# Re-timing of the GRU steps of layer 1 against the matmul units on the tensor, scalar and vector engines

A Trainium2 kernel in raw Bass, reviewed for correctness before it was run.

## The reference

~~~python
import numpy as np
import jax
import jax.numpy as jnp
def _softmax(x, axis=-1):
    return jax.nn.softmax(x, axis=axis)
def _gelu(x):
    return jax.nn.gelu(x, approximate=True)
def _silu(x):
    return jax.nn.silu(x)
def _sigmoid(x):
    return jax.nn.sigmoid(x)
def _layernorm(x, axis=-1, eps=1e-05):
    m = jnp.mean(x, axis=axis, keepdims=True)
    v = jnp.var(x, axis=axis, keepdims=True)
    return (x - m) / jnp.sqrt(v + eps)
def _scatter_add(tgt, idx, src, axis=0):
    return tgt.at[idx].add(src)
def _segment_sum(src, seg, n):
    return jax.ops.segment_sum(src, seg, n)
kernel_name = 'mk_adj_resnorm_d2_adj_r2_b7542e'
def setup_inputs(seed: int=0):
    np.random.seed(seed)
    _w = jnp.asarray
    def _rec_inputs():
        import jax
        import jax.numpy as jnp
        _gk = jax.random.key(seed)
        x = -0.000929 + 1 * jax.random.normal(jax.random.fold_in(_gk, 1), (8192, 128), jnp.float32)
        _w = (1.0 + jnp.arange(8192, dtype=jnp.float32)) ** (-0.5)
        _w = _w / _w.mean()
        _pij = jnp.clip(0.000488281 * _w[:, None] * _w[None, :], 0.0, 1.0)
        _a = jax.random.uniform(jax.random.fold_in(_gk, 2), (8192, 8192)) < _pij
        _a = jnp.logical_or(_a, jnp.eye(8192, dtype=bool))
        _af = _a.astype(jnp.float32)
        _af = _af * jax.random.uniform(jax.random.fold_in(_gk, 3), (8192, 8192), jnp.float32, 0.05, 1)
        adj = _af
        return (x, adj)
    x, adj = _rec_inputs()
    def _L0_gnn_setup():
        import jax, jax.numpy as jnp
        import numpy as np
        EPS = 1e-06
        key = jax.random.key(seed)
        k1, k2, k3 = jax.random.split(key, 3)
        N, F_IN, F_OUT = (4096, 128, 128)
        x = jax.random.normal(k1, (N, F_IN), dtype=jnp.float32)
        adj = jax.random.uniform(k2, (N, N), dtype=jnp.float32)
        stdv = 1.0 / np.sqrt(F_OUT)
        weight = jax.random.uniform(k3, (F_IN, F_OUT), dtype=jnp.float32, minval=-stdv, maxval=stdv)
        return {'x': x, 'adj': adj, 'weight': weight}
    _L0_gnn_all = _L0_gnn_setup()
    _L0_gnn_in = {k: v for k, v in _L0_gnn_all.items() if k in ('weight',)}
    del _L0_gnn_all
    def _L1_gnn_setup():
        import jax, jax.numpy as jnp
        import numpy as np
        N, DIM = (8192, 128)
        def _gru_cell(x, h, W_ih, W_hh, b_ih, b_hh):
            gi = x @ W_ih.T + b_ih
            gh = h @ W_hh.T + b_hh
            i_r, i_z, i_n = jnp.split(gi, 3, axis=-1)
            h_r, h_z, h_n = jnp.split(gh, 3, axis=-1)
            r = jax.nn.sigmoid(i_r + h_r)
            z = jax.nn.sigmoid(i_z + h_z)
            n = jnp.tanh(i_n + r * h_n)
            return (1.0 - z) * n + z * h
        key = jax.random.key(seed)
        ks = jax.random.split(key, 8)
        states = jax.random.normal(ks[0], (N, DIM), dtype=jnp.float32)
        adj = jax.random.uniform(ks[1], (N, N), dtype=jnp.float32)
        s = 1.0 / np.sqrt(DIM)
        W_msg = jax.random.uniform(ks[2], (DIM, DIM), minval=-s, maxval=s, dtype=jnp.float32)
        b_msg = jax.random.uniform(ks[3], (DIM,), minval=-s, maxval=s, dtype=jnp.float32)
        W_ih = jax.random.uniform(ks[4], (3 * DIM, DIM), minval=-s, maxval=s, dtype=jnp.float32)
        W_hh = jax.random.uniform(ks[5], (3 * DIM, DIM), minval=-s, maxval=s, dtype=jnp.float32)
        b_ih = jax.random.uniform(ks[6], (3 * DIM,), minval=-s, maxval=s, dtype=jnp.float32)
        b_hh = jax.random.uniform(ks[7], (3 * DIM,), minval=-s, maxval=s, dtype=jnp.float32)
        return {'states': states, 'adj': adj, 'W_msg': W_msg, 'b_msg': b_msg, 'W_ih': W_ih, 'W_hh': W_hh, 'b_ih': b_ih, 'b_hh': b_hh}
    _L1_gnn_all = _L1_gnn_setup()
    _L1_gnn_in = {k: v for k, v in _L1_gnn_all.items() if k in ('W_msg', 'b_msg', 'W_ih', 'W_hh', 'b_ih', 'b_hh')}
    del _L1_gnn_all
    return {'x': x, 'adj': adj, 'L0_gnn_weight': _L0_gnn_in['weight'], 'L1_gnn_W_msg': _L1_gnn_in['W_msg'], 'L1_gnn_b_msg': _L1_gnn_in['b_msg'], 'L1_gnn_W_ih': _L1_gnn_in['W_ih'], 'L1_gnn_W_hh': _L1_gnn_in['W_hh'], 'L1_gnn_b_ih': _L1_gnn_in['b_ih'], 'L1_gnn_b_hh': _L1_gnn_in['b_hh']}
def reference(x, adj, L0_gnn_weight, L1_gnn_W_msg, L1_gnn_b_msg, L1_gnn_W_ih, L1_gnn_W_hh, L1_gnn_b_ih, L1_gnn_b_hh):
    import jax
    import jax.numpy as jnp
    def _L0_gnn_ref(x, adj, weight):
        import jax, jax.numpy as jnp
        import numpy as np
        EPS = 1e-06
        N = adj.shape[0]
        a_tilde = adj + jnp.eye(N, dtype=adj.dtype)
        d_inv_sqrt = jax.lax.rsqrt(jnp.sum(adj, axis=1) + EPS)
        adj_norm = d_inv_sqrt[:, None] * a_tilde * d_inv_sqrt[None, :]
        support = x @ weight
        return adj_norm @ support
    def _L1_gnn_ref(states, adj, W_msg, b_msg, W_ih, W_hh, b_ih, b_hh):
        import jax, jax.numpy as jnp
        import numpy as np
        N, DIM = (8192, 128)
        def _gru_cell(x, h, W_ih, W_hh, b_ih, b_hh):
            gi = x @ W_ih.T + b_ih
            gh = h @ W_hh.T + b_hh
            i_r, i_z, i_n = jnp.split(gi, 3, axis=-1)
            h_r, h_z, h_n = jnp.split(gh, 3, axis=-1)
            r = jax.nn.sigmoid(i_r + h_r)
            z = jax.nn.sigmoid(i_z + h_z)
            n = jnp.tanh(i_n + r * h_n)
            return (1.0 - z) * n + z * h
        agg = adj @ states
        msg = jax.nn.relu(agg @ W_msg.T + b_msg)
        return _gru_cell(msg, states, W_ih, W_hh, b_ih, b_hh)
    x = _layernorm(x + _L0_gnn_ref(x, adj, L0_gnn_weight), axis=-1)
    x = _layernorm(x + _L1_gnn_ref(x, adj, L1_gnn_W_msg, L1_gnn_b_msg, L1_gnn_W_ih, L1_gnn_W_hh, L1_gnn_b_ih, L1_gnn_b_hh), axis=-1)
    return x
_drawn_inputs = setup_inputs
def setup_inputs(seed=0):
    import zlib
    import numpy as np
    out = dict(_drawn_inputs(seed))
    spreads = {}
    factors = {'L1_gnn_b_msg': 8.0, 'L1_gnn_b_ih': 3.22, 'L1_gnn_b_hh': 5.087}
    for name, (base, spread) in spreads.items():
        noise = np.random.default_rng([zlib.crc32(name.encode()), seed]).standard_normal(out[name].shape)
        drawn = base * np.exp(spread * noise) if base else spread * noise
        out[name] = jnp.asarray(drawn.astype(out[name].dtype))
    for name, factor in factors.items():
        out[name] = (out[name] * factor).astype(out[name].dtype)
    return out
~~~

## The kernel before

This version passed the check below.

Parts that the change does not touch are left out, as marked.

~~~python
import concourse.bass as bass
from concourse import mybir
from contextlib import ExitStack
class Tally:
    def __init__(self, eng, name, start=0):
        self.eng = eng
        self.reg = eng.alloc_register(name)
        eng.reg_mov(self.reg, start)
    def now(self):
        return self.eng.snap(self.reg)
    def add(self, n):
        self.eng.reg_add(self.reg, self.reg, n)
class Chain:
    def __init__(self, eng, sem, name):
        self.eng, self.sem, self.tally, self.k, self.base = eng, sem, Tally(eng, name), 0, None
    def begin(self):
        self.k, self.base = 0, self.tally.now()
    def link(self, ins, wait=None):
        ins.then_inc(self.sem, 1)
        self.k += 1
        if wait:
            wait(self.eng, self.sem, self.base + self.k)
# ... lines 23 to 26 left out
def gnn_resnorm_kernel(nc, adj_blocks, x_t, x, w0, wmsg_t, b_msg, wih_t, whh_t, b_ih, b_hh, out):
    f32, f32r = mybir.dt.float32, mybir.dt.float32r
    ALU, ACT = mybir.AluOpType, mybir.ActivationFunctionType
    D = 128
    N = x.shape[0]
    W = 1024
    NP = N // W
    NU = W // 128
    NS = NU // 2
    HALF = 512
    NB = HALF // 128
    RING1 = NP * (NP - 1)
    PROD1 = NP * (NP + 1) // 2
    LN_EPS, DEG_EPS = 1e-5, 1e-6
    BIAS = NU
# ... lines 42 to 44 left out
    with ctx:
        def sb(name, shape, dt=f32, at=ctx):
            return at.enter_context(nc.sbuf_tensor(name, shape, dt))
        def sem(name):
            return ctx.enter_context(nc.semaphore(name))
# ... lines 50 to 75 left out
        NW = len(weights)
# ... lines 77 to 92 left out
        bank = [ctx.enter_context(nc.psum_tensor(f"bank{i}", [128, HALF], f32)) for i in range(8)]
# ... lines 94 to 139 left out
        def part1(steps):
            return {q: s for q, s in steps.items() if q < NU}
        def part2(steps):
            return {q - NU: s for q, s in steps.items() if q >= NU}
        def tail(*epilogues):
            return [step for steps in epilogues for q in sorted(steps) for step in steps[q]]
        block = ctx.enter_context(nc.Block())
        @block.sync
# ... lines 148 to 207 left out
        def _(pe):
# ... lines 209 to 239 left out
                else:
                    if lower:
                        ring_product(0)
                    degrees()
                product1(c + P, diag, diag_in, P * 16 + 16)
                blocks1.add(P + 1)
            pe.wait_ge(consts, 2)
            pe.wait_ge(zeroed, 4)
            pe.wait_ge(weights_in, NW * 16)
            pe.matmul(acc0[0][:, 0:128], zeros[0:1, 0:128], zeros[0:1, 0:128], start=True, stop=True)\
              .then_inc(prod_done, BIAS)
            def support(P, s, first=False):
                pe.wait_ge(xt_in[s], P * 8 + (16 - 8 * s))
                if not first:
                    pe.wait_ge(supp_ready, P - 1)
                for b in range(NU):
                    mm = pe.matmul(supp[s][b // NB][:, (b % NB) * D:(b % NB + 1) * D],
                                   xt[:, s, b * 128:(b + 1) * 128], w0_s[:, :], start=True, stop=True)
                mm.then_inc(supp_done, 1)
            support(0, 0, True)
            support(1, 1, True)
            with pe.Fori(1, NP // 2) as i:
                support(i * 2, 0)
                support(i * 2 + 1, 1)
            panel1(0, 0)
            panel1(1, 1)
            with pe.Fori(2, NP) as P:
                panel1(P, 2)
            units = Tally(pe, "pe_units")
            def multiply(layers, begin, freed=None, steps={}):
                u = units.now()
                for q in range(NU):
                    pe.wait_ge(lo_ready, u + (q + 1))
                    for l in layers:
                        for h in range(2):
                            first = begin and q == 0
                            if first and freed:
                                freed(l, h)
                            cols = slice(h * HALF, (h + 1) * HALF)
                            acc = (acc0, acc1)[l][h][:, :]
                            pe.matmul(acc, f_parts[:, q % 4, 1, l, :], a_hi[:, q % 4, cols],
                                      start=first, stop=False, skip_group_check=True)
                            pe.matmul(acc, f_parts[:, q % 4, 1, l, :], a_lo[:, q % 4, cols],
                                      start=False, stop=False, skip_group_check=True)
                            pe.matmul(acc, f_parts[:, q % 4, 0, l, :], a_hi[:, q % 4, cols],
                                      start=False, stop=True, skip_group_check=True).then_inc(done[l][h], 1)
                    for step in steps.get(q, ()):
                        step()
                units.add(NU)
            def turn(h, p):
                pe.wait_ge(tall_ready[h], p + 1)
                if not isinstance(p, int) or p:
                    pe.wait_ge(turned_used[h], p)
                for b in range(NB):
                    t = pe.transpose(tr[h][:, b * 128:(b + 1) * 128], tall[:, h, b * 128:(b + 1) * 128], ident[:, :])
                t.then_inc(turned[h], 1)
            pe.wait_ge(feat0_ready, 2 * NP)
            turn(0, 0)
            turn(1, 0)
            pe.wait_ge(part_ready, 2 * NP)
            multiply((0, 1), True)
            with pe.Fori(0, NP - 2) as i:
                def freed2(l, h):
                    if l == 0:
                        pe.wait_ge(tall_ready[h], i + 2)
                    else:
                        pe.wait_ge(kept[h], i + 1)
                multiply((0, 1), True, freed2, {0: [lambda: turn(0, i + 1), lambda: turn(1, i + 1)]})
                with pe.Fori(0, i + 1) as k:
                    multiply((0, 1), False)
            def x1_step(h, p):
                pe.wait_ge(x1_ready, p * 2 + (h + 1))
                if h == 1:
                    pe.wait_ge(x1t_ready, p * 2 + 1)
                for b in range(NB):
                    t = pe.transpose(p_tr[:, b * 128:(b + 1) * 128], xin[:, h * NB + b, :], ident[:, :])
                t.then_inc(x1t_done, 1)
            def msg_step(P, h, p):
                wait_alone(pe, agg_ready[h], p + 1)
                pe.matmul(p_msg[:, :], wmsg_s[:, :], part[:, bass.ds(P * W + h * HALF, HALF)], start=True, stop=True)\
                  .then_inc(msg_done, 1)
            def gates_step(h, p):
                pe.wait_ge(msg_ready, p * 2 + (h + 1))
                pe.wait_ge(x1t_ready, p * 2 + (h + 1))
                if h == 1:
                    pe.wait_ge(npre_ready, p * 2 + 1)
                m, s = msgt[:, h, :], x1t[:, h, :]
                for g, bank_g in ((0, p_r), (1, p_z)):
                    pe.matmul(bank_g[:, :], wih_s[:, g * D:(g + 1) * D], m, start=True, stop=False)
                    pe.matmul(bank_g[:, :], whh_s[:, g * D:(g + 1) * D], s, start=False, stop=True)
                pe.matmul(p_in[:, :], wih_s[:, 2 * D:3 * D], m, start=True, stop=True)
                pe.matmul(p_hn[:, :], whh_s[:, 2 * D:3 * D], s, start=True, stop=True).then_inc(gates_done, 1)
            def rows_step(h, p):
                pe.wait_ge(sum_ready, p * 2 + (h + 1))
                pe.wait_ge((x1t_ready, msg_ready)[h], p * 2 + 2)
                for b in range(NB):
                    t = pe.transpose(p_rows[h][:, b * 128:(b + 1) * 128], tall[:, h, b * 128:(b + 1) * 128], ident[:, :])
                t.then_inc(rows_done, 1)
            def gru_steps(P, p):
                return {0: [lambda: x1_step(0, p), lambda: msg_step(P, 0, p)],
                        2: [lambda: gates_step(0, p), lambda: x1_step(1, p), lambda: msg_step(P, 1, p)],
                        4: [lambda: gates_step(1, p)], 6: [lambda: rows_step(0, p)], 9: [lambda: rows_step(1, p)]}
            def freed3(p):
                return lambda l, h: pe.wait_ge(agg_ready[h], p + 1)
            multiply((1,), True, lambda l, h: pe.wait_ge(kept[h], NP - 1),
                     {0: [lambda: turn(0, NP - 1)], 1: [lambda: turn(1, NP - 1)]})
            with pe.Fori(0, NP - 1) as k:
                multiply((1,), False)
            for h in range(2):
                pe.wait_ge(turned_used[h], NP)
            multiply((1,), True, freed3(0), part1(gru_steps(NP - 1, 0)))
            multiply((1,), True, freed3(1), part2(gru_steps(NP - 1, 0)))
            multiply((1,), False, None, part1(gru_steps(0, 1)))
            multiply((1,), False, None, part2(gru_steps(0, 1)))
            with pe.Fori(0, NP - 4) as k:
                multiply((1,), False)
            with pe.Fori(0, NP - 4) as i:
                steps = gru_steps(NP - 2 - i, i + 2)
                multiply((1,), True, freed3(i + 2), part1(steps))
                multiply((1,), False, None, part2(steps))
                with pe.Fori(0, NP - 4 - i) as k:
                    multiply((1,), False)
            multiply((1,), True, freed3(NP - 2), part1(gru_steps(2, NP - 2)))
            multiply((1,), False, None, part2(gru_steps(2, NP - 2)))
            for step in tail(gru_steps(1, NP - 1)):
                step()
        @block.scalar
        def _(act):
            blocks1 = Tally(act, "act_blocks1")
            for dst, src in weights:
                act.dma_start(dst, src).then_inc(weights_in, 16)
            def stage1(c, T):
                for q in range(NU):
                    act.wait_ge(prod_done, c * NU + (q - 4 + 1 + BIAS))
                    act.activation(feat_stage[:, q % 4, :], feat[:, bass.ds(T * NU + q, 1), 0, :]
                                   .rearrange("p o f -> p (o f)"), ACT.Copy).then_inc(staged, 1)
            def panel1(P, lower):
                c = blocks1.now()
                if lower:
                    act.wait_ge(feat0_ready, P * 2)
                    with act.Fori(0, P) as t:
                        stage1(c + t, t)
                act.wait_ge(feat0_ready, P * 2 + 2)
                stage1(c + P, P)
                act.wait_ge(prod_done, (c + P) * NU + (NU + BIAS))
                for h in range(2):
                    act.activation(part[:, bass.ds(P * W + h * HALF, HALF)], acc0[h][:, :], ACT.Copy)\
                       .then_inc(part_ready, 1)
                blocks1.add(P + 1)
            with act.Fori(0, NP // 2) as i:
                for s in range(2):
                    act.wait_ge(supp_done, i * 2 + (s + 1))
                    for h in range(2):
                        ins = act.activation(feat[:, bass.ds(i * (2 * NU) + (s * NU + h * NB), NB), 1, :],
                                             supp[s][h][:, :].rearrange("p (b f) -> p b f", b=NB), ACT.Copy)
                    ins.then_inc(supp_ready, 1)
            panel1(0, False)
            with act.Fori(1, NP) as P:
                panel1(P, True)
            units = Tally(act, "act_units", NU)
            def split_hi(T, sweep, first=False, steps={}):
                u = 0 if first else units.now()
                for q in range(NU):
                    if q % 2 == 0:
                        act.wait_ge(ring_in[q // 2], u * 2 + (RING1 + 1) * 16)
                    if q >= 4 or not first:
                        act.wait_ge(done[1][1], u + (q - 4 + 1))
                    act.activation(a_hi[:, q % 4, :], ring[:, q // 2, q % 2, :], ACT.Copy)
                    to = f_parts[:, q % 4, 1, :, :] if sweep == 2 else f_parts[:, q % 4, :, 1, :]
                    act.activation(to, feat[:, bass.ds(T * NU + q, 1), :, :]
                                   .rearrange("p o l f -> p (o l) f"), ACT.Copy).then_inc(hi_ready, 1)
                    for step in steps.get(q, ()):
                        step(u)
                if not first:
                    units.add(NU)
            def keep(P, h, p):
                def step(u):
                    act.wait_ge(done[1][h], u)
                    act.wait_ge(tall_ready[h], p + 1)
                    act.activation(part[:, bass.ds(P * W + h * HALF, HALF)], acc1[h][:, :], ACT.Copy)\
                       .then_inc(kept[h], 1)
                return step
            act.wait_ge(prod_done, PROD1 * NU + BIAS)
            act.wait_ge(feat1_ready, 2)
            split_hi(NP - 1, 2, first=True)
            with act.Fori(0, NP - 2) as i:
                split_hi(NP - 1, 2, steps={2: [keep(NP - 2 - i, 0, i + 1), keep(NP - 2 - i, 1, i + 1)]})
                act.wait_ge(feat1_ready, i * 2 + 4)
                with act.Fori(0, i + 1) as k:
                    split_hi(NP - 2 - k, 2)
            def x1t_step(h, p):
                def step(u):
                    act.wait_ge(x1t_done, p * 2 + (h + 1))
                    act.activation(x1t[:, h, :], p_tr[:, :], ACT.Copy).then_inc(x1t_ready, 1)
                    act.wait_ge(msg_done, p * 2 + (h + 1))
                    act.activation(msgt[:, h, :], p_msg[:, :], ACT.Relu, bias=bmsg_s[:, 0:1]).then_inc(msg_ready, 1)
                return step
            def rz_step(h, p):
                def step(u):
                    act.wait_ge(gates_done, p * 2 + (h + 1))
                    act.activation(gr[:, h, :], p_r[:, :], ACT.Sigmoid, bias=brz[:, 0:1])
                    act.activation(gz[:, h, :], p_z[:, :], ACT.Sigmoid, bias=brz[:, 1:2], scale=-1.0)\
                       .then_inc(rz_ready, 1)
                return step
            def n_step(h, p):
                def step(u):
                    act.wait_ge(npre_ready, p * 2 + (h + 1))
                    act.activation(gn[:, h, :], gn[:, h, :], ACT.Tanh, bias=bih_s[:, 2:3]).then_inc(n_ready, 1)
                return step
            def gru_steps(p):
                return {3: [x1t_step(0, p)], 5: [rz_step(0, p)], 6: [x1t_step(1, p)], 7: [n_step(0, p)],
                        8: [rz_step(1, p)], 10: [n_step(1, p)]}
            def round_step(T):
                def step(u):
                    act.activation(rounded.bitcast(f32r), feat[:, bass.ds(T * NU, NU), 1, :], ACT.Copy)\
                       .then_inc(x1_rounded, 1)
                return step
            def keep_hi_step(T, n):
                def step(u):
                    wait_alone(act, x1_lo_kept, n + 1)
                    act.activation(feat[:, bass.ds(T * NU, NU), 1, :], rounded, ACT.Copy).then_inc(x1_hi_kept, 1)
                return step
            round_step(NP - 1)(None)
            keep_hi_step(NP - 1, 0)(None)
            act.wait_ge(x1_hi_kept, 1)
            split_hi(NP - 1, 3, steps={2: [keep(0, 0, NP - 1), keep(0, 1, NP - 1)], 3: [round_step(NP - 2)],
                                       6: [keep_hi_step(NP - 2, 1)]})
            act.wait_ge(feat1_ready, 2 * NP)
            with act.Fori(0, NP - 2) as k:
                wait_alone(act, x1_hi_kept, k + 2)
                split_hi(NP - 2 - k, 3, steps={3: [round_step(NP - 3 - k)], 6: [keep_hi_step(NP - 3 - k, k + 2)]})
            act.wait_ge(x1_hi_kept, NP)
            split_hi(0, 3)
            split_hi(0, 3, steps=part1(gru_steps(0)))
            split_hi(NP - 2, 3, steps=part2(gru_steps(0)))
            split_hi(NP - 3, 3, steps=part1(gru_steps(1)))
            split_hi(NP - 4, 3, steps=part2(gru_steps(1)))
            with act.Fori(0, NP - 4) as k:
                split_hi(NP - 5 - k, 3)
            with act.Fori(0, NP - 4) as i:
                split_hi(NP - 3 - i, 3, steps=part1(gru_steps(i + 2)))
                split_hi(NP - 4 - i, 3, steps=part2(gru_steps(i + 2)))
                with act.Fori(i, NP - 4) as k:
                    split_hi(NP - 5 - k, 3)
            split_hi(1, 3, steps=part1(gru_steps(NP - 2)))
            split_hi(0, 3, steps=part2(gru_steps(NP - 2)))
            for step in tail(gru_steps(NP - 1)):
                step(None)
        @block.vector
        def _(dve):
            chain = Chain(dve, dve_chain, "dve_chain_at")
            dve.memset(zeros[:, :], 0.0)
            dve.memset(ones[:, :], 1.0).then_inc(zeroed, 2)
            dve.memset(eps_ln[:, :, :], LN_EPS).then_inc(zeroed, 1)
            dve.wait_ge(weights_in, NW * 16)
            dve.tensor_tensor(brz[:, 0:1], bih_s[:, 0:1], bhh_s[:, 0:1], ALU.add)
            dve.scalar_tensor_tensor(brz[:, 1:2], bih_s[:, 1:2], -1.0, bhh_s[:, 1:2], ALU.mult, ALU.subtract)\
               .then_inc(zeroed, 1)
            cs = colsum[:, :, :].rearrange("p u c -> p (u c)")
            def add_up(tile, sem_done, first=False):
                t = tile.rearrange("p u c -> p (u c)")
                if first:
                    dve.tensor_copy(cs, t).then_inc(sem_done, 1)
                else:
                    dve.tensor_tensor(cs, cs, t, ALU.add).then_inc(sem_done, 1)
            dve.memset(mhalf[:, :, :], -0.5).then_inc(sum_done, NS)
            def ring_sum(n, s, first=False):
                dve.wait_ge(ring_in[s], n * 16 + 16)
                if not first:
                    dve.wait_ge(sum_done, n * NS + (NS + s))
                add_up(ring[:, s], sum_done, first=first)
            def sums(n, blocks, diag_sums=None):
                with dve.Fori(0, blocks) as k:
                    if diag_sums is not None:
                        dve.wait_ge(dsum_done, diag_sums)
                    for s in range(NS):
                        ring_sum(n + k, s)
            def diag_sums(P, value):
                for s in range(NS):
                    dve.wait_ge(diag_in[s], P * 16 + 16)
                    if s == 0:
                        dve.wait_ge(sum_done, value)
                    else:
                        dve.wait_ge(dsum_done, P * NS + s)
                    add_up(diag[:, s], dsum_done)
            def start_sums(P):
                for s in range(2, NS):
                    ring_sum(P * (NP - 1), s)
            def end_sums(P, last=False):
                dve.wait_ge(sum_done, P * ((NP - 1) * NS) + NP * NS)
                dve.wait_ge(dsum_done, P * NS + NS)
                dve.tensor_tensor(csum[:, :], colsum[:, 0, :], colsum[:, 1, :], ALU.add).then_inc(csum_ready, 1)
                if not last:
                    dve.wait_ge(csum_ready, P + 1)
                    ring_sum(P * (NP - 1) + (NP - 1), 0, first=True)
                dve.wait_ge(deg_done, P + 1)
                dve.tensor_scalar(deg[:, :, 0], p_deg[:, 0:NU], DEG_EPS, None, ALU.add).then_inc(deg_ready, 1)
                if not last:
                    ring_sum(P * (NP - 1) + (NP - 1), 1)
                wait_alone(dve, dinv_ready, P + 1)
                for h in range(2):
                    t0 = P * NU + h * NB
                    dve.tensor_tensor(feat[:, bass.ds(t0, NB), 0, :], feat[:, bass.ds(t0, NB), 1, :],
                                      dinv[:, bass.ds(t0, NB), :].to_broadcast([128, NB, D]), ALU.mult)\
                       .then_inc(feat0_ready, 1)
            ring_sum(0, 0, first=True)
            ring_sum(0, 1)
            with dve.Fori(0, 2) as P:
                start_sums(P)
                sums(P * (NP - 1) + 1, NP - 2)
                diag_sums(P, P * ((NP - 1) * NS) + NP * NS)
                end_sums(P)
# ... lines 552 to 580 left out
                for b in range(NB):
                    last = dve.bn_stats(stats[:, h, b, :], rows(b))
                chain.link(last, wait_alone)
                for b in range(NB):
                    last = dve.bn_aggr(mv[:, h, b, :], stats[:, h, b, :])
                last.then_inc(var_ready, 1)
            def normalize(h, rows, to, at):
                dve.wait_ge(rstd_ready, at)
                for b in range(NB):
                    last = dve.tensor_scalar(to(b), rows(b), mv[:, h, b, 0:1], rstd[:, h, b, :],
                                             ALU.subtract, ALU.mult)
                return last
            def tall_step(P, h, p):
                def step(u):
                    wait_alone(dve, done[0][h], u)
                    dve.tensor_tensor(tall[:, h, :], part[:, bass.ds(P * W + h * HALF, HALF)], acc0[h][:, :],
                                      ALU.add).then_inc(tall_ready[h], 1)
                return step
            def rows_step(P, h, p):
                def step(u):
                    t0 = P * NU + h * NB
                    yh = y[:, h, :, :]
                    dve.wait_ge(turned[h], p + 1)
                    ins = dve.tensor_tensor(yh, feat[:, bass.ds(t0, NB), 0, :],
                                            tr[h][:, :].rearrange("p (b f) -> p b f", b=NB), ALU.add)
                    chain.link(ins)
                    ins = dve.tensor_tensor(yh, yh, dinv[:, bass.ds(t0, NB), :].to_broadcast([128, NB, D]), ALU.mult)
                    ins.then_inc(turned_used[h], 1)
                    dve.wait_ge(turned_used[h], p + 1)
                    dve.wait_ge(xin_in, p * 16 + 16)
                    chain.link(dve.tensor_tensor(yh, yh, xin[:, h * NB:(h + 1) * NB, :], ALU.add))
                    norm_stats(h, lambda b: y[:, h, b, :])
                return step
            def x1_step(P, h, p):
                def step(u):
                    t0 = P * NU + h * NB
                    normalize(h, lambda b: y[:, h, b, :],
                              lambda b: feat[:, bass.ds(t0 + b, 1), 1, :].rearrange("p o f -> p (o f)"),
                              p * 2 + (h + 1)).then_inc(feat1_ready, 1)
                return step
            def layer0_steps(P, p):
                return {2: [tall_step(P, 0, p), tall_step(P, 1, p)], 4: [rows_step(P, 0, p)],
                        5: [rows_step(P, 1, p), x1_step(P, 0, p)], 6: [x1_step(P, 1, p)]}
            dve.wait_ge(feat0_ready, 2 * NP)
            chain.begin()
            for h in range(2):
                dve.wait_ge(part_ready, 2 * NP)
                cols = slice((NP - 1) * W + h * HALF, (NP - 1) * W + (h + 1) * HALF)
                ins = dve.tensor_copy(tall[:, h, :], part[:, cols])
                ins.then_inc(tall_ready[h], 1)
                dve.wait_ge(tall_ready[h], 1)
                chain.link(dve.memset(part[:, cols], 0.0))
            for h in range(2):
                rows_step(NP - 1, h, 0)(0)
                x1_step(NP - 1, h, 0)(0)
            chain.end()
            dve.wait_ge(feat1_ready, 2)
            split_lo(NP - 1, 2, first=True)
            with dve.Fori(0, NP - 2) as i:
                split_lo(NP - 1, 2, steps=layer0_steps(NP - 2 - i, i + 1))
                wait_alone(dve, feat1_ready, i * 2 + 4)
                with dve.Fori(0, i + 1) as k:
                    split_lo(NP - 2 - k, 2)
            def agg_step(P, h):
                def step(u):
                    wait_alone(dve, done[1][h], u)
                    half = part[:, bass.ds(P * W + h * HALF, HALF)]
                    dve.tensor_tensor(half, half, acc1[h][:, :], ALU.add).then_inc(agg_ready[h], 1)
                return step
            def npre_step(h, p):
                def step(u):
                    n = gn[:, h, :]
                    dve.wait_ge(rz_ready, p * 2 + (h + 1))
                    chain.link(dve.scalar_tensor_tensor(n, p_hn[:, :], bhh_s[:, 2:3], gr[:, h, :], ALU.add, ALU.mult))
                    dve.tensor_tensor(n, n, p_in[:, :], ALU.add).then_inc(npre_ready, 1)
                return step
            def sum_step(h, p):
                def step(u):
                    t = tall[:, h, :]
                    dve.wait_ge(x1t_ready, p * 2 + (h + 1))
                    dve.wait_ge(n_ready, p * 2 + (h + 1))
                    chain.link(dve.tensor_tensor(t, x1t[:, h, :], gn[:, h, :], ALU.subtract))
                    chain.link(dve.tensor_tensor(t, t, gz[:, h, :], ALU.mult))
                    dve.scalar_tensor_tensor(t, x1t[:, h, :], 2.0, t, ALU.mult, ALU.subtract).then_inc(sum_ready, 1)
                return step
            def new_row(h, b):
                return p_rows[h][:, b * 128:(b + 1) * 128]
            def out_stats_step(h, p):
                def step(u):
                    dve.wait_ge(rows_done, p * 2 + (h + 1))
                    norm_stats(h, lambda b: new_row(h, b))
                return step
            def out_step(h, p):
                def step(u):
                    normalize(h, lambda b: new_row(h, b), lambda b: y[:, h, b, :], p * 2 + (2 * NP + h + 1))\
                        .then_inc(rows_used, 1)
                return step
            def agg_steps(P):
                return {1: [agg_step(P, 0), agg_step(P, 1)]}
            def gru_steps(p):
                return {5: [npre_step(0, p)], 7: [sum_step(0, p)],
                        8: [npre_step(1, p)], 10: [sum_step(1, p), out_stats_step(0, p)], 11: [out_step(0, p)],
                        12: [out_stats_step(1, p)], 13: [out_step(1, p)]}
            def keep_lo_step(T, n):
                def step(u):
                    wait_alone(dve, x1_rounded, n + 1)
                    dve.tensor_tensor(feat[:, bass.ds(T * NU, NU), 0, :], feat[:, bass.ds(T * NU, NU), 1, :],
                                      rounded, ALU.subtract).then_inc(x1_lo_kept, 1)
                return step
            keep_lo_step(NP - 1, 0)(None)
            steps = layer0_steps(0, NP - 1)
            steps[4] = [keep_lo_step(NP - 2, 1)] + steps[4]
            split_lo(NP - 1, 3, steps=steps)
            dve.wait_ge(feat1_ready, 2 * NP)
            with dve.Fori(0, NP - 2) as k:
                split_lo(NP - 2 - k, 3, steps={4: [keep_lo_step(NP - 3 - k, k + 2)]})
            split_lo(0, 3)
            split_lo(0, 3, steps=agg_steps(NP - 1) | part1(gru_steps(0)))
            split_lo(NP - 2, 3, steps=agg_steps(0) | part2(gru_steps(0)))
            split_lo(NP - 3, 3, steps=part1(gru_steps(1)))
            split_lo(NP - 4, 3, steps=part2(gru_steps(1)))
            with dve.Fori(0, NP - 4) as k:
                split_lo(NP - 5 - k, 3)
            with dve.Fori(0, NP - 4) as i:
                split_lo(NP - 3 - i, 3, steps=agg_steps(NP - 2 - i) | part1(gru_steps(i + 2)))
                split_lo(NP - 4 - i, 3, steps=part2(gru_steps(i + 2)))
                with dve.Fori(i, NP - 4) as k:
                    split_lo(NP - 5 - k, 3)
            split_lo(1, 3, steps=agg_steps(2) | part1(gru_steps(NP - 2)))
            split_lo(0, 3, steps=part2(gru_steps(NP - 2)))
            u = units.now()
            chain.begin()
            for step in tail(agg_steps(1), gru_steps(NP - 1)):
                step(u)
            chain.end()
        @block.gpsimd
        def _(pool):
            pool.memset(ident[:, :], 0.0).then_inc(consts, 0 + 1)
            pool.wait_ge(consts, 1)
            pool.affine_select(out=ident[:, :], in_=ident[:, :], compare_op=ALU.not_equal, fill=1.0,
                               base=0, pattern=[[-1, 128]], channel_multiplier=1).then_inc(consts, 1)
            pool.wait_ge(zeroed, 4)
            pool.wait_ge(sum_done, NS)
            def load_xt(P, s):
                pool.dma_start(xt[:, s, :], x_t[:, bass.ds(P * W, W)]).then_inc(xt_in[s], 16)
            load_xt(0, 0)
            load_xt(1, 1)
            with pool.Fori(1, NP // 2) as i:
                for s in range(2):
                    wait_alone(pool, supp_done, i * 2 + (s - 1))
                    load_xt(i * 2 + s, s)
            with pool.Fori(0, NP) as P:
                pool.wait_ge(deg_ready, P + 1)
                pool.tensor_tensor(dinv[:, bass.ds(P * NU, NU), :], deg[:, :, :], mhalf[:, :, :], ALU.pow)\
                    .then_inc(dinv_ready, 1)
            def deviation(h, at):
                pool.wait_ge(var_ready, at)
                pool.tensor_tensor(var[:, h, :, :], mv[:, h, :, 1:2], eps_ln[:, 0:NB, :], ALU.add).then_inc(veps_ready, 1)
                pool.wait_ge(veps_ready, at)
                pool.tensor_tensor(rstd[:, h, :, :], var[:, h, :, :], mhalf[:, 0:NB, :], ALU.pow).then_inc(rstd_ready, 1)
            with pool.Fori(0, NP) as p:
                pool.dma_start(xin[:, :, :], x_rows[:, bass.ds((NP - 1 - p) * NU, NU), :]).then_inc(xin_in, 16)
                for h in range(2):
                    deviation(h, p * 2 + (h + 1))
            pool.wait_ge(x1_hi_kept, NP)
            def layer1(P, p):
                for h in range(2):
                    t0 = P * NU + h * NB
                    pool.tensor_tensor(xin[:, h * NB:(h + 1) * NB, :], feat[:, bass.ds(t0, NB), 0, :],
                                       feat[:, bass.ds(t0, NB), 1, :], ALU.add).then_inc(x1_ready, 1)
                for h in range(2):
                    deviation(h, p * 2 + (2 * NP + h + 1))
                    pool.wait_ge(rows_used, p * 2 + (h + 1))
                    pool.dma_start(out_rows[:, bass.ds(P * NU + h * NB, NB), :], y[:, h, :, :])\
                        .then_inc(stored[h], 16)
                for h in range(2):
                    wait_alone(pool, stored[h], p * 16 + 16)
            layer1(NP - 1, 0)
            layer1(0, 1)
            with pool.Fori(0, NP - 2) as i:
                layer1(NP - 2 - i, i + 2)
def kernel(x, adj, L0_gnn_weight, L1_gnn_W_msg, L1_gnn_b_msg, L1_gnn_W_ih, L1_gnn_W_hh, L1_gnn_b_ih, L1_gnn_b_hh):
    import numpy as np
    import concourse.bacc as bacc
    from concourse.bass_utils import run_bass_kernel_spmd
    W, NP, D = 1024, 8, 128
    a = np.asarray(adj).reshape(NP, W, NP, 4, 2, 128).transpose(0, 2, 3, 5, 4, 1)
    blocks = np.empty((NP * NP, 4, 128, 2, W), a.dtype)
    for P in range(NP):
        for k in range(NP):
            blocks[P * NP + k] = a[P, (P - k) % NP]
    c = np.ascontiguousarray
    arrays = {
        "adj_blocks": blocks,
        "x_t": c(np.asarray(x).T),
        "x": c(np.asarray(x)),
        "w0": c(np.asarray(L0_gnn_weight)),
        "wmsg_t": c(np.asarray(L1_gnn_W_msg).T),
        "b_msg": c(np.asarray(L1_gnn_b_msg).reshape(1, D).T),
        "wih_t": c(np.asarray(L1_gnn_W_ih).T),
        "whh_t": c(np.asarray(L1_gnn_W_hh).T),
        "b_ih": c(np.asarray(L1_gnn_b_ih).reshape(3, D).T),
        "b_hh": c(np.asarray(L1_gnn_b_hh).reshape(3, D).T),
    }
    nc = bacc.Bacc("TRN2", target_bir_lowering=False, num_devices=1)
    aps = {n: nc.dram_tensor(n, v.shape, mybir.dt.from_np(v.dtype), kind="ExternalInput").ap()
           for n, v in arrays.items()}
    out = nc.dram_tensor("out", (NP * W, D), mybir.dt.float32, kind="ExternalOutput").ap()
    gnn_resnorm_kernel(nc, **aps, out=out)
    return run_bass_kernel_spmd(nc, [arrays], core_ids=[0]).results[0]["out"]
~~~

## The change

The GRU of each finished panel but the last is spread over sixteen later matmul units (two adjacency blocks), and each engine runs its GRU steps at fixed unit numbers. The change moves the gate matmuls, second-half transposes and message matmuls one unit earlier on the tensor engine. It packs the scalar and vector steps more tightly behind them and spreads the output statistics and normalisation over later units. The aim is a shorter dependent chain with fewer stalls, with the same arithmetic and the same order of GRU steps on every engine.

~~~diff
--- before.py
+++ after.py
@@ -336,10 +336,10 @@
                     t = pe.transpose(p_rows[h][:, b * 128:(b + 1) * 128], tall[:, h, b * 128:(b + 1) * 128], ident[:, :])
                 t.then_inc(rows_done, 1)
             def gru_steps(P, p):
                 return {0: [lambda: x1_step(0, p), lambda: msg_step(P, 0, p)],
-                        2: [lambda: gates_step(0, p), lambda: x1_step(1, p), lambda: msg_step(P, 1, p)],
-                        4: [lambda: gates_step(1, p)], 6: [lambda: rows_step(0, p)], 9: [lambda: rows_step(1, p)]}
+                        1: [lambda: gates_step(0, p), lambda: x1_step(1, p), lambda: msg_step(P, 1, p)],
+                        3: [lambda: gates_step(1, p)], 6: [lambda: rows_step(0, p)], 9: [lambda: rows_step(1, p)]}
             def freed3(p):
                 return lambda l, h: pe.wait_ge(agg_ready[h], p + 1)
             multiply((1,), True, lambda l, h: pe.wait_ge(kept[h], NP - 1),
                      {0: [lambda: turn(0, NP - 1)], 1: [lambda: turn(1, NP - 1)]})
@@ -446,10 +446,10 @@
                     act.wait_ge(npre_ready, p * 2 + (h + 1))
                     act.activation(gn[:, h, :], gn[:, h, :], ACT.Tanh, bias=bih_s[:, 2:3]).then_inc(n_ready, 1)
                 return step
             def gru_steps(p):
-                return {3: [x1t_step(0, p)], 5: [rz_step(0, p)], 6: [x1t_step(1, p)], 7: [n_step(0, p)],
-                        8: [rz_step(1, p)], 10: [n_step(1, p)]}
+                return {3: [x1t_step(0, p)], 4: [rz_step(0, p)], 5: [x1t_step(1, p)], 6: [n_step(0, p)],
+                        7: [rz_step(1, p)], 8: [n_step(1, p)]}
             def round_step(T):
                 def step(u):
                     act.activation(rounded.bitcast(f32r), feat[:, bass.ds(T * NU, NU), 1, :], ACT.Copy)\
                        .then_inc(x1_rounded, 1)
@@ -677,11 +677,11 @@
                 return step
             def agg_steps(P):
                 return {1: [agg_step(P, 0), agg_step(P, 1)]}
             def gru_steps(p):
-                return {5: [npre_step(0, p)], 7: [sum_step(0, p)],
-                        8: [npre_step(1, p)], 10: [sum_step(1, p), out_stats_step(0, p)], 11: [out_step(0, p)],
-                        12: [out_stats_step(1, p)], 13: [out_step(1, p)]}
+                return {5: [npre_step(0, p)], 6: [sum_step(0, p)],
+                        7: [npre_step(1, p)], 8: [sum_step(1, p)], 10: [out_stats_step(0, p)], 11: [out_step(0, p)],
+                        13: [out_stats_step(1, p)], 14: [out_step(1, p)]}
             def keep_lo_step(T, n):
                 def step(u):
                     wait_alone(dve, x1_rounded, n + 1)
                     dve.tensor_tensor(feat[:, bass.ds(T * NU, NU), 0, :], feat[:, bass.ds(T * NU, NU), 1, :],
~~~

## The check

The check is the build for the chip, then a run in the instruction-level simulator with its race detector on. The run must end, and the outputs must be finite and agree with the reference within bounds. The ways it can end:

A. it passes
B. a data race: two accesses to the same memory (SBUF, PSUM or DRAM) that nothing orders, a PSUM bank conflict among them
C. a semaphore race: a wait that different increments can meet, or an increment or clear that is not ordered with a wait and can change what the wait sees
D. deadlock or hang: instructions wait on each other for ever, whether the build finds the cycle, the simulator stops, or the run times out
E. NaN or inf turns up in an output or on the way
F. wrong values: finite, but they differ from the reference by more than the check allows
G. a read of memory that was never written or still holds another tile's data, or an access out of bounds
H. the build refuses the kernel: no space, an operand or instruction that the hardware rules do not allow, or a check of the builder such as low-precision accumulation
I. the chip stops the program with an error

## The review, before the run

The change edits only the unit keys. Flattened in key order, each engine's step list is the same before and after.
- PE: x1(0), msg(0), gates(0), x1(1), msg(1), gates(1), rows(0), rows(1).
- ACT: x1t(0), rz(0), x1t(1), n(0), rz(1), n(1).
- DVE: npre(0), sum(0), npre(1), sum(1), then stats and out for each half.

`tail(...)` therefore emits the same epilogue. Two things that can break are a cycle through the unit waits, and a hazard that was ordered only by a unit wait.

**Deadlock (highest risk).** Write M[q], H[q] and L[q] for unit q on PE, ACT and DVE. H[q] waits for `done[1][1]` at `u + (q - 4 + 1)`, which is M[q-4]. M[q] waits for `lo_ready`, which is L[q]. L[q] follows H[q].
- gates(0) after M[1] needs x1t(0), which sits after H[3]. H[3] needs only the previous block. x1t(0) needs PE's unit-0 steps, and msg(0) needs `agg_ready` from DVE after L[1]. Closed.
- rz(0) after H[4] needs M[0] and gates(0). Closed.
- x1t(1) after H[5] needs M[1], plus x1(1) and msg(1), which PE issues in unit 1. Closed.
- gates(1) after M[3] needs x1t(1) after H[5], and npre(0) after L[5]. H[5] needs only M[1]. npre(0) needs rz(0). Closed. With gates(1) after M[3], ACT may run as far as H[7].
- n(0) after H[6] needs M[2] and npre(0). sum(0) after L[6] needs n(0). Closed.
- rz(1) after H[7] needs M[3] and gates(1). npre(1) after L[7] needs rz(1). Closed.
- n(1) after H[8] needs M[4] and npre(1). sum(1) after L[8] needs n(1). Closed.
- rows(0) after M[6] needs sum(0) after L[6]. rows(1) after M[9] needs sum(1) after L[8]. Closed.
- out_stats(0) after L[10] needs rows(0), and H[10] needs only M[6]. out_stats(1) after L[13] needs rows(1) after M[9], and H[13] needs M[9]. Closed.

The tightest case is p = 0. There M[8] opens a new accumulation and waits `freed3(1)`, which is `agg_ready` = 2. That comes from DVE after L[9], behind sum(1). L[9] needs M[5] through H[9], and the aggregate step needs M[7]. Neither needs M[8], so this closes.

At p = 1, M[16] is followed by x1(0), which waits on Pool. Pool needs out(1) after L[14], which needs M[10]. This closes.

**PSUM.**
- msg(1) overwrites `p_msg` with no wait of its own on ACT's read. gates(0) still precedes it in the same list and waits `msg_ready, p * 2 + (h + 1)`.
- x1(1) waits `x1t_ready, p * 2 + 1` before rewriting `p_tr`.
- gates(1) waits `npre_ready`, which follows `rz_ready`, so all four gate banks are free.
- rows(h) waits for `(x1t_ready, msg_ready)[h]` at `p * 2 + 2`, consistent with sharing the `p_tr` and `p_msg` banks.
- The next panel's x1(0) waits `x1_ready`. Pool raises it only after `rows_used` reaches both halves, so the later out(1) remains covered.

The PSUM page of the Trainium skill says that two engines on one bank and quadrant collide even when both only read. Each shared bank here passes between engines through a semaphore.

**SBUF.**
- `gr`, `gz`, `gn`, `x1t`, `msgt`, `tall` and `y` are indexed by h.
- Reuse in panel p+1 is ordered through `rows_used`, then `stored`, then `x1_ready`. None of this used a unit wait.
- agg to msg keeps an explicit `wait_alone(pe, agg_ready[h], p + 1)`, so losing the implied L[2] wait costs nothing.

**Counts.** Each semaphore gets the same increments per panel in the same order, so the `p * 2 + (h + 1)` thresholds still match. Pool's `deviation` sees half 0 then half 1.

**Dictionaries.** `agg_steps` uses key 1. DVE part 1 has 5, 6, 7, and part 2 has 0, 2, 3, 5, 6, so `|` drops nothing. No key exceeds 15. npre(1) moves to part 1 and sum(1) stays in part 2. Their hand-over uses `npre_ready` and `n_ready`, and the `Chain` base is a running tally.

**Numerics, shapes, uninitialised reads.** No operand, dtype or operation changes.

**Least trusted place.** The body of `split_lo` is not shown. The argument assumes that it looks back no further than ACT does and wraps the steps in `chain.begin`/`end`. The p = 0 second block leans on it most.

Chances: A 88%, B 4%, C 1%, D 4%, E 0.5%, F 1%, G 0.5%, H 0.5%, I 0.5%.

Forecast: A

## The result

The version passed the check.

## An earlier try

An earlier version of this change deadlocked:

~~~text
DeadlockException: Deadlock detected!
simulate(): machine quiescent with 22 timeline(s) still parked — deadlock:
  core 0 I-1974: parked on DeviceAcquire { device: Engine { engine: PE, component: WAIT_STAGE }, role: OTHER, parts: DeviceParts { mask: 65535, mode: 0 } }
  core 0 I-1974: parked on SemWait { wait: SyncWait { sync_type: semaphore, id: 150, ant_name: Some("agg_ready0"), wait_mode: sem_ge_imm, wait_value: Some(2), wait_reg: None }, receive_overhead_ns: 29 }
  core 0 I-1975: parked on DeviceAcquire { device: Engine { engine: PE, component: WAIT_STAGE }, role: OTHER, parts: DeviceParts { mask: 65535, mode: 0 } }
  core 0 I-1976: parked on DeviceAcquire { device: Engine { engine: PE, component: WAIT_STAGE }, role: OTHER, parts: DeviceParts { mask: 65535, mode: 0 } }
  core 0 I-1978: parked on DeviceAcquire { device: Engine { engine: PE, component: WAIT_STAGE }, role: OTHER, parts: DeviceParts { mask: 65535, mode: 0 } }
  core 0 I-1979: parked on DeviceAcquire { device: Engine { engine: PE, component: WAIT_STAGE }, role: OTHER, parts: DeviceParts { mask: 65535, mode: 0 } }
[cut]
~~~

From that version to this one:

~~~diff
--- before.py
+++ after.py
@@ -673,19 +673,19 @@
             def out_step(h, p):
                 def step(u):
                     normalize(h, lambda b: new_row(h, b), lambda b: y[:, h, b, :], p * 2 + (2 * NP + h + 1))\
                         .then_inc(rows_used, 1)
                 return step
             def agg_steps(P):
                 return {1: [agg_step(P, 0), agg_step(P, 1)]}
             def gru_steps(p):
                 return {5: [npre_step(0, p)], 6: [sum_step(0, p)],
-                        7: [npre_step(1, p)], 9: [sum_step(1, p)], 10: [out_stats_step(0, p)], 11: [out_step(0, p)],
+                        7: [npre_step(1, p)], 8: [sum_step(1, p)], 10: [out_stats_step(0, p)], 11: [out_step(0, p)],
                         13: [out_stats_step(1, p)], 14: [out_step(1, p)]}
             def keep_lo_step(T, n):
                 def step(u):
                     wait_alone(dve, x1_rounded, n + 1)
                     dve.tensor_tensor(feat[:, bass.ds(T * NU, NU), 0, :], feat[:, bass.ds(T * NU, NU), 1, :],
                                       rounded, ALU.subtract).then_inc(x1_lo_kept, 1)
                 return step
             keep_lo_step(NP - 1, 0)(None)
             steps = layer0_steps(0, NP - 1)
~~~

## Which parts matter

Each of these was run through the same check:

- the change without its part at lines 340 to 341 (from `2: [lambda: gates_step(0, p), lambda: x1_step(1, p), lambda: msg_step(`) of the kernel before: passed the check
- the change without its part at lines 450 to 451 (from `return {3: [x1t_step(0, p)], 5: [rz_step(0, p)], 6: [x1t_step(1, p)], `) of the kernel before: passed the check
- the change without its part at lines 681 to 683 (from `return {5: [npre_step(0, p)], 7: [sum_step(0, p)],`) of the kernel before: passed the check

## Why

The change moves steps between unit numbers without changing any engine's order among its GRU steps. It holds on three points: no step is lost in a merge, no wait closes a cycle, and each step bank is still handed over by a semaphore.

**The merge of step tables.** The vector engine runs `split_lo(NP - 2, 3, steps=agg_steps(0) | part2(gru_steps(0)))`. `agg_steps` has the single key 1, and `part2` maps key q to `q - NU` with NU = 8. With keys 8, 10, 11, 13 and 14 in the second half, part 2 holds 0, 2, 3, 5 and 6, so `|` keeps every entry. The other `agg_steps(...) |` lines join `part1`, whose keys are 5, 6 and 7. `tail` concatenates and cannot lose a step.

The earlier try differs only in `9: [sum_step(1, p)]`. Key 9 becomes key 1 in part 2. In a dict union the right side wins, so `sum_step(1, 0)` replaces both aggregate steps of panel 0.

In vector-engine order, `split_lo(0, 3, steps=agg_steps(NP - 1) | ...)` raises `agg_ready[0]` to 1. The next line should raise it to 2 and no longer does. The next `agg_steps` stands later, inside `dve.Fori(0, NP - 4) as i`.

On the tensor engine, the first wait for 2 in code order is `freed3(1)`, at the head of the second `multiply` with `gru_steps(NP - 1, 0)`. Every later unit stands behind it. The scalar engine waits `done[1][1], u + (q - 4 + 1)`, so it stops four units on, and the vector engine cannot reach the later `agg_steps`. The log shows a wait for that value: PE parked on `agg_ready0` with `wait_value: Some(2)`.

`msg_step(0, 0, 1)` waits for the same value later, so the log alone does not say which instruction is I-1974. The rest of the log is cut.

**Cycles through the units.** Write M, H and L for unit q on the tensor, scalar and vector engines. M[q] needs L[q] through `lo_ready`, L[q] is taken to need H[q], and H[q] needs M[q-4].
- A scalar step after H[a] may wait for a tensor step after M[m] or a vector step after L[d] only if m and d are at most a. The new values are rz(0) at 4 for gates(0) at 1, x1t(1) at 5 for 1, n(0) at 6 for npre(0) at 5, rz(1) at 7 for gates(1) at 3, and n(1) at 8 for npre(1) at 7.
- A vector or tensor step after unit d may wait for a scalar step at most up to unit d + 4, and a vector step for one unit less where M[d] itself waits for an aggregate step after L[d+1], as M[8] does at p = 0. sum(1) at 8 waits for n(1) at 8, and gates(1) at 3 waits for x1t(1) at 5.

This slack agrees with the runs that left out one part at a time, all of which passed. With the old scalar keys, n(1) sits at 10 and sum(1) at 8, inside the limit.

A slip the other way, npre(1) at 9 against n(1) at 8, would close a cycle: H[8] would be followed by a wait for a step after L[9], which needs H[9]. Not run.

**Shared banks.** `p_msg` is rewritten by msg(1) only after gates(0) has waited `msg_ready`. `p_tr` is guarded by `x1t_ready, p * 2 + 1`. The gate banks are guarded by `npre_ready`. Output rows are held until `rows_used`, which Pool waits for before the next panel's `x1_ready`. None of these waits names a unit.

**Not settled.** The body of `split_lo`, the ring loads and the bank aliases are not printed. The passing run covers them; the reading above does not.

## On a chip

The waits are on order rather than time, so the reading of the code gives no new timing dependence on a chip, but no chip run is shown. The Trainium skill's PSUM page says that two engines in the same bank and 32-partition quadrant at once end in an error status, so the semaphore hand-overs of the step banks matter there too. Nothing shown says whether the new unit numbers are faster.

## The review in hindsight

The forecast was right. The step on which the earlier try failed is here one sentence: "part 2 has 0, 2, 3, 5, 6, so `|` drops nothing." The earlier try shows that a one-unit move of sum(1), from 8 to 9, puts key 1 in that list and loses the aggregate steps.

The ranking could have been sharper. That check stood below the bank and count checks, and "Least trusted place" went to the unseen body of `split_lo`, which the reading indeed could not settle. The `agg_steps(0) | part2(gru_steps(0))` line is printed, and it is the only merge of aggregate steps with second-half GRU steps. It deserved a place near the top, together with the remark that no GRU step of the vector engine may sit at unit 9.

The unit-by-unit deadlock trace was sound, including the p = 0 case, where the aggregate for panel 0 now comes behind sum(1). The three runs with a part left out agree with it.

## What to carry to other kernels

When steps are scheduled by keys in a table, check each place where two tables are merged, after any shift of keys: a `|` on equal keys drops the left entry silently, and in the earlier try the lost increments became a deadlock on another engine. Then write down, for each cross-engine wait, how many units one engine may run ahead of the other, and test every moved step against that number. Order within one engine can stay the same while a merge still loses work.
